# A change to a kernel

A Trainium2 kernel in raw Bass. Each change is traced through the code before it is run; then its result is given, and at the end why.

## The inputs

From the reference program:

~~~python
kernel_name = 'mk_macaron_d1_jaxref_r4_a3cb0b'
~~~

The reference program's inputs, by name, type and shape:

~~~text
L0_attn_x: float32 [2, 2048, 256]
L0_attn_Wq: float32 [256, 256]
L0_attn_bq: float32 [256]
L0_attn_Wk: float32 [256, 1024]
L0_attn_bk: float32 [1024]
L0_attn_Wv: float32 [256, 1024]
L0_attn_bv: float32 [1024]
L0_attn_Wo: float32 [1024, 256]
L0_attn_bo: float32 [256]
L0_attn_Wc: float32 [16, 64]
L0_ffn_W_r: float32 [256, 256]
L0_ffn_W_k: float32 [256, 256]
L0_ffn_W_v: float32 [256, 256]
L0_ffn_mu_r: float32 [256]
L0_ffn_mu_k: float32 [256]
~~~

## The kernel

This version passes the check below. Parts that the changes do not touch are left out, as marked.

~~~python
import concourse.bass as bass
from concourse import mybir
from contextlib import ExitStack
def macaron_block(nc, x, out, ffn_wr, ffn_wk, ffn_wv, mu_r, mu_k, wq, bq, wk_t, bk, wc_t, wv, bv, wo, bo,
                  qk_scratch, shift_scratch, den_scratch, rden_scratch):
    fp32, bf16, i32 = mybir.dt.float32, mybir.dt.bfloat16, mybir.dt.int32
    ALU, ACT, AX = mybir.AluOpType, mybir.ActivationFunctionType, mybir.AxisListType
    P = 128
    C = wq.shape[2]
    BATCH = qk_scratch.shape[0]
    T = x.shape[0] // BATCH
    KT = C // P
    CH = 512
    NCH = T // CH
    BPC = CH // P
    NBLK = T // P
    HEADS, LAT = 16, 64
    HD = C // HEADS
    PAIRS = HEADS // 2
    PRODUCTS = ((0, 0), (0, 1), (0, 2), (1, 0), (1, 1), (2, 0))
    QROWS = len(PRODUCTS) * HD + 1
    SCALE = LAT ** -0.5
    EPS = 1e-5
    SAFE = 35.0 / SCALE
    MARGIN = 1.01
    MASKED = -3.0e38
    UNITS = []
# ... lines 28 to 30 left out
    NU = len(UNITS)
    FIRST = [u for u in range(NU) if u == 0 or UNITS[u - 1][0] != UNITS[u][0]]
    LAST = [u for u in range(NU) if u == NU - 1 or UNITS[u + 1][0] != UNITS[u][0]]
    DIAG = [sum(UNITS[v][3] for v in range(u)) for u in range(NU)]
    NDIAG = NCH * BPC
    NP_BUF = 4
    PV_LAG = 3
    GROUPS = NCH // 2
    assert NU % NP_BUF == 0 and NU % 2 == 0
    ctx = ExitStack()
    with ctx:
        def sb(name, shape, dt=fp32):
            return ctx.enter_context(nc.sbuf_tensor(name, shape, dt))
        def sem(name):
            return ctx.enter_context(nc.semaphore(name))
        w_r, w_k, w_v = sb("w_r", [P, KT, C]), sb("w_k", [P, KT, C]), sb("w_v", [P, KT, C])
        mur, muk = sb("mur", [P, KT]), sb("muk", [P, KT])
        w_q, b_q = sb("w_q", [P, KT, C]), sb("b_q", [P, KT])
        w_kc, b_kc = sb("w_kc", [P, KT, C]), sb("b_kc", [P, KT])
# ... lines 50 to 52 left out
        wc_pair = sb("wc_pair", [P, 2 * HD])
# ... lines 54 to 66 left out
        ks = [sb(f"ks{i}", [P, 2, T], bf16) for i in range(2)]
# ... lines 68 to 73 left out
        def view(t, k, n, shape):
            flat = t[:].rearrange("p a b -> p (a b)")[:, 2 * k:2 * (k + n)].bitcast(fp32)
            return flat.rearrange("p (a b) -> p a b", a=shape[0])
        W = CH * KT
# ... lines 78 to 80 left out
        diff = view(ks[1], 0, W, (KT, CH))
# ... lines 82 to 95 left out
        wk_raw = slots[:].rearrange("p a b -> p (a b)")[:, 0:PAIRS * C].rearrange("p (a b) -> p a b", a=PAIRS)
        pa, pb, pc, pd = (ctx.enter_context(nc.psum_tensor(n, [P, 2, CH], fp32)) for n in ("pa", "pb", "pc", "pd"))
        scores = [pa, pb]
        banks = [t[:, i, :] for t in (pa, pb, pc, pd) for i in range(2)]
        w_loaded, wc_zeroed, wc_loaded, wk_loaded = sem("w_loaded"), sem("wc_zeroed"), sem("wc_loaded"), sem("wk_loaded")
        attn_w_loaded = sem("attn_w_loaded")
        consts_set, ident_set, kc_done, kc_copied = sem("consts_set"), sem("ident_set"), sem("kc_done"), sem("kc_copied")
# ... lines 103 to 111 left out
        ffn_made, ffn_read, ffn_added = sem("ffn_made"), sem("ffn_read"), sem("ffn_added")
        q_made, kp_made, v_made = sem("q_made"), sem("kp_made"), sem("v_made")
        q_copied, kp_copied, squares = sem("q_copied"), sem("kp_copied"), sem("squares")
        v_stored, q_split, k_split = sem("v_stored"), sem("q_split"), sem("k_split")
        q_saved, k_saved = sem("q_saved"), sem("k_saved")
# ... lines 117 to 121 left out
        ones_rows = sem("ones_rows")
# ... lines 123 to 126 left out
        y_scaled, bo_added, o_made, o_added = sem("y_scaled"), sem("bo_added"), sem("o_made"), sem("o_added")
        g_loaded, g_scored, g_read, g_max, g_sent, g_step = (
            sem("g_loaded"), sem("g_scored"), sem("g_read"), sem("g_max"), sem("g_sent"), sem("g_step"))
        LN_TURNS, FFN_TURNS = 3 * NCH, 2 * NCH
        V_TILES = NBLK * HEADS * LAT // CH
        def ln(b, st, c):
            return b * LN_TURNS + (st * NCH + c)
        def ff(b, w, c):
            return b * FFN_TURNS + (w * NCH + c)
        def the_pair_before(pp):
            return nc.s_assert_within(pp * 2 - 1, 0, PAIRS - 1,
                                      skip_runtime_bounds_check_because="the first turn is left out")
        def wait_alone(eng, s, count):
            eng.wait_ge(s, count)
            eng.sem_inc(waited, 1)
        G_TURNS, G_STEPS = 2 * NBLK, 4
# ... lines 143 to 146 left out
        def g_turn(b, p, i):
            return (b * PAIRS + p) * G_TURNS + i
        O_BANKS = 6
        LOADS = 16 * (2 * len(PRODUCTS) + 2)
        block = ctx.enter_context(nc.Block())
        @block.sync
        def _(sp):
            for s, n in ((q_saved, 16), (k_saved, 16), (g_sent, 16), (den_sent, 48)):
                sp.sem_inc(s, n)
            def load_x0(c):
                rows = x[c * CH:(c + 1) * CH, :].rearrange("(n p) c -> p n c", p=P)
                sp.dma_start(x_sb[:, c * BPC:(c + 1) * BPC, :], rows).then_inc(x_loaded[c], 16)
            load_x0(0)
            sp.dma_start(wk_raw, wk_t).then_inc(wk_loaded, 16)
            sp.dma_start(b_k_raw[:], bk).then_inc(wk_loaded, 16)
            sp.wait_ge(wc_zeroed, 1)
            for i in range(2):
                sp.dma_start(wc_pair[i * LAT:(i + 1) * LAT, i * HD:(i + 1) * HD], wc_t).then_inc(wc_loaded, 16)
            for dst, src in ((mur, mu_r), (muk, mu_k), (w_r, ffn_wr), (w_k, ffn_wk), (w_v, ffn_wv)):
                sp.dma_start(dst[:], src).then_inc(w_loaded, 16)
            for c in range(1, NCH):
                load_x0(c)
            for dst, src in ((w_q, wq), (b_q, bq), (w_val, wv), (w_o, wo)):
                sp.dma_start(dst[:], src).then_inc(attn_w_loaded, 16)
            sp.dma_start(b_val[:], bv.to_broadcast([P, HEADS * LAT])).then_inc(attn_w_loaded, 16)
            sp.dma_start(b_o[:], bo.to_broadcast([P, C])).then_inc(attn_w_loaded, 16)
            def part_rows(b, p, what, part):
                src = qk_scratch[b, what, part, bass.ds(p * (2 * HD), 2 * HD), :]
                return src.rearrange("(h d) t -> d h t", h=2)
            def load_pair(b, p, par):
                for s, (qp, kp) in enumerate(PRODUCTS):
                    rows = slice(s * HD, (s + 1) * HD)
                    sp.dma_start(qs[par][rows, :, :], part_rows(b, p, 0, qp)).then_inc(pair_loaded[par], 16)
                    sp.dma_start(ks[par][rows, :, :], part_rows(b, p, 1, kp)).then_inc(pair_loaded[par], 16)
                src = shift_scratch[b, bass.ds(p * 2, 2), :].rearrange("(o h) t -> o h t", o=1)
                sp.dma_start(qs[par][QROWS - 1:QROWS, :, :], src).then_inc(pair_loaded[par], 16)
                sp.dma_start(vb[par][:].rearrange("p a b -> p (a b)"),
                             slots[:, bass.ds(p, 1), :].rearrange("p o n -> p (o n)")).then_inc(pair_loaded[par], 16)
# ... lines 185 to 198 left out
            def load_x(row, c):
                rows = x[bass.ds(row * T + c * CH, CH), :].rearrange("(n p) c -> p n c", p=P)
                sp.dma_start(x_sb[:, c * BPC:(c + 1) * BPC, :], rows).then_inc(x_loaded[c], 16)
            with sp.Fori(0, BATCH) as b:
                for c in range(NCH):
                    for what, parts, split, saved in ((0, q_parts, q_split, q_saved), (1, k_parts, k_split, k_saved)):
                        sp.wait_ge(split, b * NCH + (c + 1))
                        dst = qk_scratch[b, what, :, :, c * CH:(c + 1) * CH].rearrange("s (f p) t -> p (s f) t", p=P)
                        sp.dma_start(dst, parts.rearrange("p s f t -> p (s f) t")).then_inc(saved, 16)
                sp.wait_ge(shift_ready, b + 1)
                sp.dma_start(shift_scratch[b], shift).then_inc(shift_saved, 16)
                wait_alone(sp, q_saved, b * (16 * NCH) + 16 * NCH + 16)
                wait_alone(sp, k_saved, b * (16 * NCH) + 16 * NCH + 16)
                wait_alone(sp, shift_saved, b * 16 + 16)
                wait_alone(sp, xnt_made, ln(b, 2, 0))
                wait_alone(sp, flag_ready, b + 1)
                general = sp.value_load(flag[0:1, 0:1], min_val=0, max_val=HEADS)
                with sp.If(general > 0):
                    with sp.Fori(0, PAIRS) as p:
                        for s, (qp, kp) in enumerate(PRODUCTS):
                            rows = slice(s * HD, (s + 1) * HD)
                            sp.dma_start(qs[0][rows, :, :], part_rows(b, p, 0, qp)).then_inc(g_loaded, 16)
                            sp.dma_start(ks[0][rows, :, :], part_rows(b, p, 1, kp)).then_inc(g_loaded, 16)
                        sp.wait_ge(g_max, b * PAIRS + p + 1)
                        dst = shift_scratch[b, bass.ds(p * 2, 2), :].rearrange("h (n p) -> p h n", p=P)
                        with nc.allow_non_contiguous_dma(reason="a column of maxima becomes a row"):
                            sp.dma_start(dst, g_shift[:]).then_inc(g_sent, 16)
                        wait_alone(sp, g_sent, (b * PAIRS + p) * 16 + 32)
                with sp.Else():
# ... lines 228 to 242 left out
                for c in range(NCH):
                    sp.wait_ge(ffn_added, ff(b, 1, c) + 1)
                    rows = out[bass.ds(b * T + c * CH, CH), :].rearrange("(n p) c -> p n c", p=P)
                    sp.dma_start(rows, x_sb[:, c * BPC:(c + 1) * BPC, :]).then_inc(out_stored[c], 16)
                    wait_alone(sp, out_stored[c], b * 16 + 16)
                    with sp.If(b < BATCH - 1):
                        row = nc.s_assert_within(b + 1, 0, BATCH - 1,
                                                 skip_runtime_bounds_check_because="the last row is left out")
                        load_x(row, c)
            sp.wait_ge(rden_back, 32 * PAIRS * BATCH)
        @block.tensor
        def _(pe):
            mm = nc.tensor.matmul
            def transposes(b, st, c):
                pe.wait_ge(xn_ready, ln(b, st, c) + 1)
                pe.wait_ge(xnt_copied, ln(b, st, c) + 1)
                for ft in range(KT):
                    for i in range(BPC):
                        last = nc.tensor.transpose(pa[:, ft, i * P:(i + 1) * P], xn[c % 2][:, i, ft * P:(ft + 1) * P],
                                                   ident[:])
                last.then_inc(xnt_made, 1)
            def ffn(b, w):
                for c in range(NCH):
                    pe.wait_ge(mixed, ff(b, w, c) + 1 + 1)
                    pe.wait_ge(gate_ready, ff(b, w, c) + 1)
                    if w == 1 and c == 0:
                        pe.wait_ge(o_added, b * NBLK + NBLK)
                    for i in range(BPC):
                        for kt in range(KT):
                            last = mm(pc[:, i // 2, (i % 2) * C:(i % 2 + 1) * C], x_r[c % 2][:, kt, i * P:(i + 1) * P],
                                      w_r[:, kt, :], start=kt == 0, stop=kt == KT - 1)
                    last.then_inc(gate_made, 1)
                    pe.wait_ge(k_relu, ff(b, w, c) + 1)
                    for mt in range(KT):
                        for kt in range(KT):
                            last = mm(pb[:, mt, :], w_k[:, kt, mt * P:(mt + 1) * P], x_k[c % 2][:, kt, :],
                                      start=kt == 0, stop=kt == KT - 1)
                    last.then_inc(k_made, 1)
                    if c + 2 < NCH:
                        transposes(b, 2 * w, c + 2)
                    elif w == 0:
                        transposes(b, 1, c + 2 - NCH)
                    pe.wait_ge(kact_ready, ff(b, w, c) + 1)
                    pe.wait_ge(ffn_read, ff(b, w, c) + 1)
                    for i in range(BPC):
                        for kt in range(KT):
                            last = mm(pd[:, i // 2, (i % 2) * C:(i % 2 + 1) * C], kact[c % 2][:, kt, i * P:(i + 1) * P],
                                      w_v[:, kt, :], start=kt == 0, stop=kt == KT - 1)
                    last.then_inc(ffn_made, 1)
            def value_tile(b, half, c, i):
                tile = half * NBLK + c * BPC + i
                if tile >= 2:
                    pe.wait_ge(v_stored, b * V_TILES + (tile - 1))
                for kt in range(KT):
                    last = mm(pd[:, tile % 2, :], xt[c][:, kt, i * P:(i + 1) * P],
                              w_val[:, kt, half * CH:(half + 1) * CH], start=kt == 0, stop=kt == KT - 1)
                last.then_inc(v_made, 1)
            def projections(b):
                for c in range(NCH):
                    turn = b * NCH + c
                    pe.wait_ge(xnt_copied, ln(b, 1, c) + 1 + 1)
                    if c == 0:
                        pe.wait_ge(k_relu, ff(b, 0, NCH - 1) + 1 + 1)
                        pe.wait_ge(gate_ready, ff(b, 0, NCH - 1) + 1 + 1)
                    else:
                        pe.wait_ge(norms_read, turn)
                    for dst, wt, made in ((pb, w_q, q_made), (pc, w_kc, kp_made)):
                        if dst is pc and c > 0:
                            pe.wait_ge(kp_copied, turn)
                        for mt in range(KT):
                            for kt in range(KT):
                                last = mm(dst[:, mt, :], wt[:, kt, mt * P:(mt + 1) * P], xt[c][:, kt, :],
                                          start=kt == 0, stop=kt == KT - 1)
                        last.then_inc(made, 1)
                    if c == 0:
                        pe.wait_ge(ffn_read, ff(b, 0, NCH - 1) + 1 + 1)
                    for i in range(BPC):
                        value_tile(b, 0, c, i)
                    if c + 2 < NCH:
                        transposes(b, 1, c + 2)
                    pe.wait_ge(squares, turn * 2 + 2)
                    for what in range(2):
                        for ft in range(KT):
                            last = mm(pb[0:HEADS, what, :], head_rows[:, ft, :], sq[what][:, ft, :],
                                      start=ft == 0, stop=ft == KT - 1)
                    last.then_inc(norms_made, 1)
                for c in range(NCH):
                    for i in range(BPC):
                        value_tile(b, 1, c, i)
                    if c == 0:
                        pe.wait_ge(over_ready, b + 1)
                        wait_alone(pe, norms_read, (b + 1) * NCH)
                        mm(pb[0:1, 0, 0:1], over[:], ones[0:HEADS, 0:1], start=True, stop=True)\
                            .then_inc(over_counted, 1)
            def score(n, par, u):
                c, j, off, _ = UNITS[u]
                pe.wait_ge(exped, n * NU + (u + 1))
                for h in range(2):
                    last = mm(scores[u % 2][:, h, off:], ks[par][0:QROWS, h, j * P:(j + 1) * P],
                              qs[par][0:QROWS, h, c * CH + off:(c + 1) * CH], start=True, stop=True)
                last.then_inc(scored, 1)
            def value(n, par, u):
                c, j, off, diag = UNITS[u]
                if u in FIRST:
                    pe.wait_ge(y_copied, n * NCH + (c + 1))
                if diag:
                    pe.wait_ge(masked, n * NDIAG + (DIAG[u] + 1))
                else:
                    pe.wait_ge(exped, n * NU + (u + 2 + 1))
                for h in range(2):
                    last = mm(pc[h * LAT:(h + 1) * LAT, c % 2, off:], vb[par][:, j, h * LAT:(h + 1) * LAT],
                              probs[u % NP_BUF][:, h, off:], start=u in FIRST, stop=u in LAST)
                last.then_inc(valued, 1)
            def denominators(n, g):
                last_unit = LAST[2 * g + 1]
                pe.wait_ge(summed, n * NU + (last_unit + NP_BUF + 1))
                pe.wait_ge(den_copied, n * GROUPS + (g + 1))
                for r in range(4):
                    last = mm(pd[32 * r:32 * (r + 1), g, :], ones[:], acc[2 * g + r // 2][:, r % 2, :],
                              start=True, stop=True)
                last.then_inc(den_made, 1)
            pe.wait_ge(wk_loaded, 32)
            pe.wait_ge(wc_loaded, 32)
            pe.wait_ge(ident_set, 1)
            pe.sem_inc(valued, NP_BUF)
            pe.sem_inc(den_made, GROUPS)
            for p in range(PAIRS):
                for ct in range(KT):
                    mm(pa[:, ct, p * 2 * HD:(p + 1) * 2 * HD], wk_raw[:, p, ct * P:(ct + 1) * P], wc_pair[:],
                       start=True, stop=True)
            per = P // (2 * HD)
            for p in range(PAIRS):
                r = p % per
                last = mm(pb[32 * r:32 * (r + 1), 0, p // per:p // per + 1], wc_pair[:], b_k_raw[:, p:p + 1],
                          start=True, stop=True)
            last.then_inc(kc_done, 1)
            pe.wait_ge(w_loaded, 16 * 5)
            pe.wait_ge(consts_set, 3)
            pe.wait_ge(kc_copied, 2)
            with pe.Fori(0, BATCH) as b:
                for c in range(2):
                    transposes(b, 0, c)
                ffn(b, 0)
                pe.wait_ge(attn_w_loaded, 16 * 6)
                projections(b)
                wait_alone(pe, flag_ready, b + 1)
                general = pe.value_load(flag[0:1, 0:1], min_val=0, max_val=HEADS)
                with pe.If(general > 0):
# ... lines 391 to 402 left out
                with pe.Else():
                    pe.sem_inc(g_scored, PAIRS * G_TURNS)
                wait_alone(pe, ones_rows, b * 2 + 2)
                def arrived(n_half, par):
                    pe.wait_ge(pair_loaded[par], n_half * LOADS + LOADS)
# ... lines 408 to 437 left out
                for first in range(0, NBLK, O_BANKS):
                    blks = range(first, min(first + O_BANKS, NBLK))
                    for p in range(PAIRS):
                        if first == 0:
                            pe.wait_ge(y_scaled, b * PAIRS + (p + 1) + 1)
                        for blk in blks:
                            if p == 0 and first > 0:
                                pe.wait_ge(o_added, b * NBLK + (blk - O_BANKS + 1))
                            last = mm(banks[2 + blk % O_BANKS][:, 0:C], slots[:, p, blk * P:(blk + 1) * P],
                                      w_o[:, p, :], start=p == 0, stop=p == PAIRS - 1)
# ... lines 448 to 453 left out
        def _(act):
            A = nc.scalar.activation
            def copy_xnt(b, st, c):
                act.wait_ge(xnt_made, ln(b, st, c) + 1)
                act.wait_ge(mixed, ff(b, st // 2, c) + 1 if st != 1 else ff(b, 1, 0) + 1)
                dst = xt[c] if st == 1 else xnt[c % 2][:, :, 1:CH + 1]
                A(dst, pa[:], ACT.Copy).then_inc(xnt_copied, 1)
            def ffn(b, w):
                for c in range(NCH):
                    act.wait_ge(gate_made, ff(b, w, c) + 1)
                    if c >= 2:
                        act.wait_ge(ffn_read, ff(b, w, c - 1) + 1)
                    A(gate[c % 2].rearrange("p (a b) c -> p a (b c)", a=2), pc[:], ACT.Sigmoid).then_inc(gate_ready, 1)
                    act.wait_ge(k_made, ff(b, w, c) + 1)
                    if c >= 2:
                        act.wait_ge(ffn_made, ff(b, w, c - 1))
                    A(kact[c % 2][:], pb[:], ACT.Relu).then_inc(k_relu, 1)
                    act.wait_ge(k_relu, ff(b, w, c) + 1 + 1)
                    A(kact[c % 2][:], kact[c % 2][:], ACT.Square).then_inc(kact_ready, 1)
                    if c + 2 < NCH:
                        copy_xnt(b, 2 * w, c + 2)
                    elif w == 0:
                        copy_xnt(b, 1, c + 2 - NCH)
            def y_copy(n, p, c):
                act.wait_ge(valued, n * NU + (LAST[c] + NP_BUF + 1))
                dst = slots[:, bass.ds(p, 1), c * CH:(c + 1) * CH].rearrange("p o n -> p (o n)")
                A(dst, pc[:, c % 2, :], ACT.Copy).then_inc(y_copied, 1)
            def den_copy(n, g):
                act.wait_ge(den_made, n * GROUPS + (g + GROUPS + 1))
                act.wait_ge(den_sent, n * (16 * GROUPS) + 48)
                A(den[:, g, :], pd[:, g, :], ACT.Copy).then_inc(den_copied, 1)
            for s in (xnt_copied, gate_ready, k_relu):
                act.sem_inc(s, 1)
            act.sem_inc(exped, 2)
            act.sem_inc(y_copied, 2)
            act.sem_inc(den_copied, 2)
            act.wait_ge(kc_done, 1)
            A(w_kc[:], pa[:, :, 0:C], ACT.Copy).then_inc(kc_copied, 1)
            A(b_kc[:], pb[:, 0, 0:KT], ACT.Copy).then_inc(kc_copied, 1)
            act.wait_ge(kc_copied, 2)
            with act.Fori(0, BATCH) as b:
                for c in range(2):
                    copy_xnt(b, 0, c)
                ffn(b, 0)
                act.wait_ge(attn_w_loaded, 16 * 6)
                for c in range(NCH):
                    turn = b * NCH + c
                    for what, (src, dst, bias, made, copied) in enumerate(((pb, qf, b_q, q_made, q_copied),
                                                                           (pc, kf, b_kc, kp_made, kp_copied))):
                        act.wait_ge(made, turn + 1)
                        if c > 0:
                            act.wait_ge((q_split, k_split)[what], turn)
                        for mt in range(KT):
                            last = A(dst[:, mt, :], src[:, mt, :], ACT.Identity, bias=bias[:, mt:mt + 1])
# ... lines 508 to 510 left out
                    else:
                        act.wait_ge(ffn_read, ff(b, 1, 0) + 1)
                    for what, (src, copied) in enumerate(((qf, q_copied), (kf, kp_copied))):
                        act.wait_ge(copied, turn + 1)
                        A(sq[what], src, ACT.Square).then_inc(squares, 1)
                    if c + 2 < NCH:
                        copy_xnt(b, 1, c + 2)
# ... lines 518 to 550 left out
        def _(pool):
            g = nc.gpsimd
            g.memset(wc_pair[:], 0.0).then_inc(wc_zeroed, 1)
            pool.sem_inc(y_scaled, 1)
            g.memset(ident[:], 0.0).then_inc(pool_step, 1)
            g.memset(ones[:], 1.0).then_inc(consts_set, 1)
            g.memset(eps_half[:], -0.5).then_inc(pool_step, 1)
            g.memset(head_rows[:], 1.0).then_inc(pool_step, 1)
            g.memset(tri[:], 0.0).then_inc(pool_step, 1)
            pool.wait_ge(pool_step, 4)
            g.affine_select(out=ident[:], in_=ident[:], compare_op=ALU.not_equal, fill=1.0, base=0,
                            pattern=[[-1, P]], channel_multiplier=1).then_inc(ident_set, 1)
            g.affine_select(out=tri[:], in_=tri[:], compare_op=ALU.is_ge, fill=MASKED, base=0,
                            pattern=[[-1, P]], channel_multiplier=1).then_inc(consts_set, 1)
            hr = head_rows[:]
            g.affine_select(out=hr, in_=hr, compare_op=ALU.is_ge, fill=0.0, base=0,
                            pattern=[[P, KT], [-HD, HEADS]], channel_multiplier=1).then_inc(pool_step, 1)
            pool.wait_ge(pool_step, 5)
            g.affine_select(out=hr, in_=hr, compare_op=ALU.is_ge, fill=0.0, base=HD - 1,
                            pattern=[[-P, KT], [HD, HEADS]], channel_multiplier=-1).then_inc(consts_set, 1)
            def ln_power(b, st, c):
                turn = ln(b, st, c)
                wait_alone(pool, stats_ready, turn + 1)
                g.tensor_scalar(rstd[:, c % 2, :], mv[:, c % 2, :, 1], EPS, None, ALU.add).then_inc(pool_step, 1)
                pool.wait_ge(pool_step, turn + 6)
                g.tensor_tensor(rstd[:, c % 2, :], rstd[:, c % 2, :], eps_half[:], ALU.pow).then_inc(rstd_ready, 1)
            with pool.Fori(0, BATCH) as b:
                for st in range(2):
                    for c in range(NCH):
                        ln_power(b, st, c)
                pool.wait_ge(xn_ready, ln(b, 1, NCH - 1) + 1)
                pool.wait_ge(attn_w_loaded, 16 * 6)
                for i in range(NBLK):
                    g.tensor_tensor(x_sb[:, i, :], x_sb[:, i, :], b_o[:], ALU.add).then_inc(bo_added, 1)
                def scale_y(n, p):
                    pool.wait_ge(rden_back, n * 32 + 32)
                    pool.wait_ge(y_copied, n * NCH + (NCH + 2))
                    y = slots[:, bass.ds(p, 1), :].rearrange("p o n -> p (o n)")
                    g.tensor_tensor(y, y, rden[:].rearrange("p a b -> p (a b)"), ALU.mult).then_inc(y_scaled, 1)
                with pool.Fori(0, PAIRS // 2) as pp:
                    n0 = b * PAIRS + pp * 2
                    for par in range(2):
                        for u, (c, j, off, diag) in enumerate(UNITS):
                            if diag:
                                wait_alone(pool, exped, (n0 + par) * NU + (u + 3))
                                tile = probs[u % NP_BUF][:, :, off:off + P]
                                g.affine_select(out=tile, in_=tile, compare_op=ALU.is_ge, fill=0.0, base=0,
                                                pattern=[[0, 2], [1, P]], channel_multiplier=-1).then_inc(masked, 1)
                            if u == LAST[2]:
                                if par == 0:
                                    with pool.If(pp > 0):
                                        scale_y(n0 - 1, the_pair_before(pp))
                                else:
                                    scale_y(n0, pp * 2)
                scale_y(b * PAIRS + (PAIRS - 1), PAIRS - 1)
                for c in range(NCH):
                    ln_power(b, 2, c)
        @block.vector
        def _(dve):
            v = nc.vector
            count = [0]
            def link(b, ins, alone=False):
                count[0] += 1
                ins.then_inc(dve_step, 1)
                (wait_alone if alone else type(dve).wait_ge)(dve, dve_step, b * STEPS + count[0])
            def ln_stats(b, st, c):
                if st == 0:
                    dve.wait_ge(x_loaded[c], b * 16 + 16)
                elif st == 1:
                    dve.wait_ge(ffn_added, ff(b, 0, c) + 1)
                else:
                    dve.wait_ge(o_added, b * NBLK + (c + 1) * BPC)
                for i in range(BPC):
                    last = v.bn_stats(stats[:, c % 2, i, :], x_sb[:, c * BPC + i, :])
                link(b, last, alone=True)
                for i in range(BPC):
                    last = v.bn_aggr(mv[:, c % 2, i, :], stats[:, c % 2, i, :])
                last.then_inc(stats_ready, 1)
            def ln_apply(b, st, c):
                turn = ln(b, st, c)
                dve.wait_ge(rstd_ready, turn + 1)
                if c >= 2 or st > 0:
                    dve.wait_ge(xnt_made, turn - 1)
                for i in range(BPC):
                    last = v.tensor_scalar(xn[c % 2][:, i, :], x_sb[:, c * BPC + i, :], mv[:, c % 2, i, 0:1],
                                           rstd[:, c % 2, i:i + 1], ALU.subtract, ALU.mult)
                last.then_inc(xn_ready, 1)
            def mix(b, w, c):
                cur, old = xnt[c % 2], xnt[(c + 1) % 2]
                dve.wait_ge(xnt_copied, ln(b, 2 * w, c) + 1 + 1)
                if c == 0:
                    link(b, v.memset(cur[:, :, 0:1], 0.0))
                else:
                    link(b, v.tensor_copy(cur[:, :, 0:1], old[:, :, CH:CH + 1]))
                if c >= 2:
                    dve.wait_ge(k_made, ff(b, w, c - 1))
                link(b, v.tensor_tensor(diff, cur[:, :, 1:CH + 1], cur[:, :, 0:CH], ALU.subtract))
                for dst, mu in ((x_r, mur), (x_k, muk)):
                    for kt in range(KT):
                        last = v.scalar_tensor_tensor(dst[c % 2][:, kt, :], diff[:, kt, :], mu[:, kt:kt + 1],
                                                      cur[:, kt, 0:CH], ALU.mult, ALU.add)
                last.then_inc(mixed, 1)
            def add_ffn(b, w, c):
                dve.wait_ge(ffn_made, ff(b, w, c) + 1)
                dve.wait_ge(gate_ready, ff(b, w, c) + 1 + 1)
                if c > 0:
                    dve.wait_ge(ffn_added, ff(b, w, c))
                v.scalar_tensor_tensor(prod, pd[:].rearrange("p a (b c) -> p (a b) c", c=C), 0.5,
                                       gate[c % 2], ALU.mult, ALU.mult).then_inc(ffn_read, 1)
                dve.wait_ge(ffn_read, ff(b, w, c) + 1 + 1)
                xc = x_sb[:, c * BPC:(c + 1) * BPC, :]
                ins = v.tensor_tensor(xc, xc, prod, ALU.add)
                ins.then_inc(ffn_added, 1)
            def ffn(b, w):
                mix(b, w, 0)
                for c in range(NCH):
                    ahead = (2 * w, c + 2) if c + 2 < NCH else (1, c + 2 - NCH) if w == 0 else None
                    if ahead:
                        ln_stats(b, *ahead)
                    if c + 1 < NCH:
                        mix(b, w, c + 1)
                    if ahead:
                        ln_apply(b, *ahead)
                    add_ffn(b, w, c)
            def store_v(b, half, c, i):
                tile, blk, per = half * NBLK + c * BPC + i, c * BPC + i, PAIRS // 2
                dve.wait_ge(v_made, b * V_TILES + (tile + 1))
                dst = slots[:, half * per:(half + 1) * per, blk * P:(blk + 1) * P]
                v.tensor_tensor(dst, pd[:, tile % 2, :].rearrange("p (a b) -> p a b", a=per),
                                b_val[:, half * CH:(half + 1) * CH].rearrange("p (a b) -> p a b", a=per),
                                ALU.add).then_inc(v_stored, 1)
            dve.wait_ge(w_loaded, 16 * 5)
            dve.wait_ge(consts_set, 3)
            dve.sem_inc(summed, NP_BUF)
            for s in (ffn_read, mixed, g_read):
                dve.sem_inc(s, 1)
            with dve.Fori(0, BATCH) as b:
                for c in range(2):
                    ln_stats(b, 0, c)
                    ln_apply(b, 0, c)
                ffn(b, 0)
                dve.wait_ge(attn_w_loaded, 16 * 6)
                for c in range(NCH):
                    turn = b * NCH + c
                    if c + 2 < NCH:
                        ln_stats(b, 1, c + 2)
                        ln_apply(b, 1, c + 2)
                    for what, (src, parts, copied, saved, split) in enumerate((
                            (qf, q_parts, q_copied, q_saved, q_split), (kf, k_parts, kp_copied, k_saved, k_split))):
                        dve.wait_ge(copied, turn + 1)
                        dve.wait_ge(saved, turn * 16 + 16)
                        link(b, v.tensor_copy(parts[:, 0], src))
                        link(b, v.tensor_tensor(rest[what][:], src, parts[:, 0], ALU.subtract))
                        store_v(b, 0, c, 2 * what)
                        link(b, v.tensor_copy(parts[:, 1], rest[what][:]))
                        v.tensor_tensor(parts[:, 2], rest[what][:], parts[:, 1], ALU.subtract).then_inc(split, 1)
                        store_v(b, 0, c, 2 * what + 1)
                    dve.wait_ge(norms_made, turn + 1)
                    v.tensor_copy(qnorm[:, c * CH:(c + 1) * CH], pb[0:HEADS, 0, :])
                    v.tensor_reduce(kmax4[:, c:c + 1], pb[0:HEADS, 1, :], AX.X, ALU.max).then_inc(norms_read, 1)
                dve.wait_ge(norms_read, (b + 1) * NCH)
                v.tensor_reduce(kmax[:], kmax4[:], AX.X, ALU.max).then_inc(bound_inputs, 1)
                for i in range(2):
                    store_v(b, 1, 0, i)
                dve.wait_ge(bound_ready, b + 1)
                v.tensor_scalar(shift, qnorm, -MARGIN, None, ALU.mult).then_inc(shift_ready, 1)
                link(b, v.tensor_reduce(kmax4[:, 0:1], qnorm, AX.X, ALU.max))
                v.tensor_scalar(over[:], kmax4[:, 0:1], SAFE, None, ALU.is_gt).then_inc(over_ready, 1)
                for i in range(2, BPC):
                    store_v(b, 1, 0, i)
                dve.wait_ge(over_counted, b + 1)
                v.tensor_copy(flag[:], pb[0:1, 0, 0:1]).then_inc(flag_ready, 1)
                dve.wait_ge(k_saved, b * (16 * NCH) + 16 * NCH + 16)
                dve.wait_ge(q_saved, b * (16 * NCH) + 16 * NCH + 16)
                for i in range(2):
                    v.memset(ks[i][QROWS - 1:QROWS, :, :], 1.0).then_inc(ones_rows, 1)
                wait_alone(dve, flag_ready, b + 1)
                for c in range(1, NCH):
                    for i in range(BPC):
                        store_v(b, 1, c, i)
                general = dve.value_load(flag[0:1, 0:1], min_val=0, max_val=HEADS)
                with dve.If(general > 0):
# ... lines 733 to 738 left out
                            def g_link(ins, step):
                                ins.then_inc(g_step, 1)
                                dve.wait_ge(g_step, turn * G_STEPS + step)
# ... lines 742 to 758 left out
                def invert(n):
                    dve.wait_ge(den_back, n * 16 + 16)
                    v.reciprocal(rden_c[:], den_c[:]).then_inc(rden_made, 1)
# ... lines 762 to 783 left out
                invert(b * PAIRS + (PAIRS - 1))
                dve.wait_ge(bo_added, (b + 1) * NBLK)
                for blk in range(NBLK):
                    dve.wait_ge(o_made, b * NBLK + (blk + 1))
                    v.tensor_tensor(x_sb[:, blk, :], x_sb[:, blk, :], banks[2 + blk % O_BANKS][:, 0:C],
                                    ALU.add).then_inc(o_added, 1)
                    if blk in (O_BANKS - 1, 2 * O_BANKS - 1):
                        c = blk // O_BANKS
                        ln_stats(b, 2, c)
                        ln_apply(b, 2, c)
                ffn(b, 1)
            assert count[0] == STEPS, count[0]
STEPS = 53
_IN = ["x", "ffn_wr", "ffn_wk", "ffn_wv", "mu_r", "mu_k", "wq", "bq", "wk_t", "bk", "wc_t", "wv", "bv", "wo", "bo"]
def _layout(inputs):
    import numpy as np
    a = {k.removeprefix("L0_"): np.asarray(v) for k, v in inputs.items()}
    def rows(w, n=128):
        return np.ascontiguousarray(w.reshape(-1, n, w.shape[-1]).transpose(1, 0, 2))
    def cols(v, n=128):
        return np.ascontiguousarray(v.reshape(-1, n).T)
    return {
        "x": a["attn_x"].reshape(-1, a["attn_x"].shape[-1]),
        "ffn_wr": rows(a["ffn_W_r"].T), "ffn_wk": rows(a["ffn_W_k"].T), "ffn_wv": rows(a["ffn_W_v"].T),
        "mu_r": cols(a["ffn_mu_r"]), "mu_k": cols(a["ffn_mu_k"]),
        "wq": rows(a["attn_Wq"]), "bq": cols(a["attn_bq"]),
        "wk_t": rows(a["attn_Wk"].T), "bk": cols(a["attn_bk"]), "wc_t": np.ascontiguousarray(a["attn_Wc"].T),
        "wv": rows(a["attn_Wv"]), "bv": a["attn_bv"].reshape(1, -1), "wo": rows(a["attn_Wo"]),
        "bo": a["attn_bo"].reshape(1, -1),
    }
def kernel(**inputs):
# ... lines 815 to 821 left out
    ins = [nc.dram_tensor(f"in_{k}", arrays[f"in_{k}"].shape, mybir.dt.from_np(arrays[f"in_{k}"].dtype),
                          kind="ExternalInput").ap() for k in _IN]
    out = nc.dram_tensor("out", (batch * t, c), mybir.dt.float32, kind="ExternalOutput").ap()
    qk = nc.dram_tensor("qk_scratch", (batch, 2, 3, c, t), mybir.dt.bfloat16, kind="Internal").ap()
    shift = nc.dram_tensor("shift_scratch", (batch, heads, t), mybir.dt.bfloat16, kind="Internal").ap()
    den = nc.dram_tensor("den_scratch", (2, 4, 512), mybir.dt.float32, kind="Internal").ap()
    rden = nc.dram_tensor("rden_scratch", (2, 4, 512), mybir.dt.float32, kind="Internal").ap()
# ... lines 829 to 832 left out
~~~

## The check

Each version is built for the chip and then run in the instruction-level simulator with its race detector on. The run must end, and the outputs must be finite and agree with the reference within bounds. A version can fail by a data race, a semaphore race, a deadlock, NaN or inf, wrong values, a read of memory that it has not written, or a refusal by the build. The simulator fills memory that was never written with NaN and refuses most reads of bytes that still belong to an earlier tile.

## Change 1, to the kernel above

~~~diff
--- before.py
+++ after.py
@@ -263,6 +263,9 @@
                 last.then_inc(xnt_made, 1)
             def ffn(b, w):
                 for c in range(NCH):
+                    if w == 1 and c == NCH - 1:
+                        with pe.If(b < BATCH - 1):
+                            transposes(b + 1, 0, 0)
                     pe.wait_ge(mixed, ff(b, w, c) + 1 + 1)
                     pe.wait_ge(gate_ready, ff(b, w, c) + 1)
                     if w == 1 and c == 0:
@@ -282,6 +285,9 @@
                         transposes(b, 2 * w, c + 2)
                     elif w == 0:
                         transposes(b, 1, c + 2 - NCH)
+                    elif c == NCH - 1:
+                        with pe.If(b < BATCH - 1):
+                            transposes(b + 1, 0, 1)
                     pe.wait_ge(kact_ready, ff(b, w, c) + 1)
                     pe.wait_ge(ffn_read, ff(b, w, c) + 1)
                     for i in range(BPC):
@@ -306,7 +312,7 @@
                         pe.wait_ge(gate_ready, ff(b, 0, NCH - 1) + 1 + 1)
                     else:
                         pe.wait_ge(norms_read, turn)
-                    for dst, wt, made in ((pb, w_q, q_made), (pc, w_kc, kp_made)):
+                    for what, (dst, wt, made) in enumerate(((pb, w_q, q_made), (pc, w_kc, kp_made))):
                         if dst is pc and c > 0:
                             pe.wait_ge(kp_copied, turn)
                         for mt in range(KT):
@@ -314,10 +320,10 @@
                                 last = mm(dst[:, mt, :], wt[:, kt, mt * P:(mt + 1) * P], xt[c][:, kt, :],
                                           start=kt == 0, stop=kt == KT - 1)
                         last.then_inc(made, 1)
-                    if c == 0:
-                        pe.wait_ge(ffn_read, ff(b, 0, NCH - 1) + 1 + 1)
-                    for i in range(BPC):
-                        value_tile(b, 0, c, i)
+                        if c == 0 and what == 0:
+                            pe.wait_ge(ffn_read, ff(b, 0, NCH - 1) + 1 + 1)
+                        for i in range(2):
+                            value_tile(b, 0, c, 2 * what + i)
                     if c + 2 < NCH:
                         transposes(b, 1, c + 2)
                     pe.wait_ge(squares, turn * 2 + 2)
@@ -361,14 +367,15 @@
                     last = mm(pd[32 * r:32 * (r + 1), g, :], ones[:], acc[2 * g + r // 2][:, r % 2, :],
                               start=True, stop=True)
                 last.then_inc(den_made, 1)
-            pe.wait_ge(wk_loaded, 32)
-            pe.wait_ge(wc_loaded, 32)
             pe.wait_ge(ident_set, 1)
             pe.sem_inc(valued, NP_BUF)
             pe.sem_inc(den_made, GROUPS)
+            transposes(0, 0, 0)
+            pe.wait_ge(wk_loaded, 32)
+            pe.wait_ge(wc_loaded, 32)
             for p in range(PAIRS):
                 for ct in range(KT):
-                    mm(pa[:, ct, p * 2 * HD:(p + 1) * 2 * HD], wk_raw[:, p, ct * P:(ct + 1) * P], wc_pair[:],
+                    mm(pc[:, ct, p * 2 * HD:(p + 1) * 2 * HD], wk_raw[:, p, ct * P:(ct + 1) * P], wc_pair[:],
                        start=True, stop=True)
             per = P // (2 * HD)
             for p in range(PAIRS):
@@ -378,10 +385,9 @@
             last.then_inc(kc_done, 1)
             pe.wait_ge(w_loaded, 16 * 5)
             pe.wait_ge(consts_set, 3)
+            transposes(0, 0, 1)
             pe.wait_ge(kc_copied, 2)
             with pe.Fori(0, BATCH) as b:
-                for c in range(2):
-                    transposes(b, 0, c)
                 ffn(b, 0)
                 pe.wait_ge(attn_w_loaded, 16 * 6)
                 projections(b)
@@ -460,6 +466,9 @@
                 A(dst, pa[:], ACT.Copy).then_inc(xnt_copied, 1)
             def ffn(b, w):
                 for c in range(NCH):
+                    if w == 1 and c == NCH - 1:
+                        with act.If(b < BATCH - 1):
+                            copy_xnt(b + 1, 0, 0)
                     act.wait_ge(gate_made, ff(b, w, c) + 1)
                     if c >= 2:
                         act.wait_ge(ffn_read, ff(b, w, c - 1) + 1)
@@ -474,6 +483,9 @@
                         copy_xnt(b, 2 * w, c + 2)
                     elif w == 0:
                         copy_xnt(b, 1, c + 2 - NCH)
+                    elif c == NCH - 1:
+                        with act.If(b < BATCH - 1):
+                            copy_xnt(b + 1, 0, 1)
             def y_copy(n, p, c):
                 act.wait_ge(valued, n * NU + (LAST[c] + NP_BUF + 1))
                 dst = slots[:, bass.ds(p, 1), c * CH:(c + 1) * CH].rearrange("p o n -> p (o n)")
@@ -487,13 +499,13 @@
             act.sem_inc(exped, 2)
             act.sem_inc(y_copied, 2)
             act.sem_inc(den_copied, 2)
+            copy_xnt(0, 0, 0)
             act.wait_ge(kc_done, 1)
-            A(w_kc[:], pa[:, :, 0:C], ACT.Copy).then_inc(kc_copied, 1)
+            A(w_kc[:], pc[:, :, 0:C], ACT.Copy).then_inc(kc_copied, 1)
             A(b_kc[:], pb[:, 0, 0:KT], ACT.Copy).then_inc(kc_copied, 1)
             act.wait_ge(kc_copied, 2)
+            copy_xnt(0, 0, 1)
             with act.Fori(0, BATCH) as b:
-                for c in range(2):
-                    copy_xnt(b, 0, c)
                 ffn(b, 0)
                 act.wait_ge(attn_w_loaded, 16 * 6)
                 for c in range(NCH):
@@ -574,14 +586,22 @@
                 g.tensor_scalar(rstd[:, c % 2, :], mv[:, c % 2, :, 1], EPS, None, ALU.add).then_inc(pool_step, 1)
                 pool.wait_ge(pool_step, turn + 6)
                 g.tensor_tensor(rstd[:, c % 2, :], rstd[:, c % 2, :], eps_half[:], ALU.pow).then_inc(rstd_ready, 1)
+            for c in range(2):
+                ln_power(0, 0, c)
             with pool.Fori(0, BATCH) as b:
                 for st in range(2):
-                    for c in range(NCH):
+                    for c in range(2 if st == 0 else 0, NCH):
                         ln_power(b, st, c)
                 pool.wait_ge(xn_ready, ln(b, 1, NCH - 1) + 1)
                 pool.wait_ge(attn_w_loaded, 16 * 6)
                 for i in range(NBLK):
                     g.tensor_tensor(x_sb[:, i, :], x_sb[:, i, :], b_o[:], ALU.add).then_inc(bo_added, 1)
+                wait_alone(pool, k_saved, b * (16 * NCH) + 16 * NCH + 16)
+                wait_alone(pool, q_saved, b * (16 * NCH) + 16 * NCH + 16)
+                wait_alone(pool, bo_added, (b + 1) * NBLK)
+                for i in range(2):
+                    g.memset(ks[i][QROWS - 1:QROWS, :, :], 1.0).then_inc(ones_rows, 1)
+                    wait_alone(pool, ones_rows, b * 2 + (i + 1))
                 def scale_y(n, p):
                     pool.wait_ge(rden_back, n * 32 + 32)
                     pool.wait_ge(y_copied, n * NCH + (NCH + 2))
@@ -605,6 +625,9 @@
                 scale_y(b * PAIRS + (PAIRS - 1), PAIRS - 1)
                 for c in range(NCH):
                     ln_power(b, 2, c)
+                with pool.If(b < BATCH - 1):
+                    for c in range(2):
+                        ln_power(b + 1, 0, c)
         @block.vector
         def _(dve):
             v = nc.vector
@@ -613,7 +636,7 @@
                 count[0] += 1
                 ins.then_inc(dve_step, 1)
                 (wait_alone if alone else type(dve).wait_ge)(dve, dve_step, b * STEPS + count[0])
-            def ln_stats(b, st, c):
+            def ln_stats(b, st, c, ahead=False):
                 if st == 0:
                     dve.wait_ge(x_loaded[c], b * 16 + 16)
                 elif st == 1:
@@ -622,7 +645,7 @@
                     dve.wait_ge(o_added, b * NBLK + (c + 1) * BPC)
                 for i in range(BPC):
                     last = v.bn_stats(stats[:, c % 2, i, :], x_sb[:, c * BPC + i, :])
-                link(b, last, alone=True)
+                link(b - 1 if ahead else b, last, alone=True)
                 for i in range(BPC):
                     last = v.bn_aggr(mv[:, c % 2, i, :], stats[:, c % 2, i, :])
                 last.then_inc(stats_ready, 1)
@@ -635,16 +658,17 @@
                     last = v.tensor_scalar(xn[c % 2][:, i, :], x_sb[:, c * BPC + i, :], mv[:, c % 2, i, 0:1],
                                            rstd[:, c % 2, i:i + 1], ALU.subtract, ALU.mult)
                 last.then_inc(xn_ready, 1)
-            def mix(b, w, c):
+            def mix(b, w, c, ahead=False):
                 cur, old = xnt[c % 2], xnt[(c + 1) % 2]
+                now = b - 1 if ahead else b
                 dve.wait_ge(xnt_copied, ln(b, 2 * w, c) + 1 + 1)
                 if c == 0:
-                    link(b, v.memset(cur[:, :, 0:1], 0.0))
+                    link(now, v.memset(cur[:, :, 0:1], 0.0))
                 else:
-                    link(b, v.tensor_copy(cur[:, :, 0:1], old[:, :, CH:CH + 1]))
-                if c >= 2:
+                    link(now, v.tensor_copy(cur[:, :, 0:1], old[:, :, CH:CH + 1]))
+                if c >= 2 or ahead:
                     dve.wait_ge(k_made, ff(b, w, c - 1))
-                link(b, v.tensor_tensor(diff, cur[:, :, 1:CH + 1], cur[:, :, 0:CH], ALU.subtract))
+                link(now, v.tensor_tensor(diff, cur[:, :, 1:CH + 1], cur[:, :, 0:CH], ALU.subtract))
                 for dst, mu in ((x_r, mur), (x_k, muk)):
                     for kt in range(KT):
                         last = v.scalar_tensor_tensor(dst[c % 2][:, kt, :], diff[:, kt, :], mu[:, kt:kt + 1],
@@ -661,16 +685,23 @@
                 xc = x_sb[:, c * BPC:(c + 1) * BPC, :]
                 ins = v.tensor_tensor(xc, xc, prod, ALU.add)
                 ins.then_inc(ffn_added, 1)
+            def normalise(b, st, c, ahead=False):
+                ln_stats(b, st, c, ahead)
+                ln_apply(b, st, c)
             def ffn(b, w):
-                mix(b, w, 0)
-                for c in range(NCH):
-                    ahead = (2 * w, c + 2) if c + 2 < NCH else (1, c + 2 - NCH) if w == 0 else None
-                    if ahead:
-                        ln_stats(b, *ahead)
+                normalise(b, 2 * w, 2)
+                for c in range(NCH):
                     if c + 1 < NCH:
                         mix(b, w, c + 1)
-                    if ahead:
-                        ln_apply(b, *ahead)
+                    if c + 3 < NCH:
+                        normalise(b, 2 * w, c + 3)
+                    elif w == 0:
+                        normalise(b, 1, c + 3 - NCH)
+                    elif c >= 2:
+                        with dve.If(b < BATCH - 1):
+                            normalise(b + 1, 0, c - 2, ahead=True)
+                            if c == NCH - 1:
+                                mix(b + 1, 0, 0, ahead=True)
                     add_ffn(b, w, c)
             def store_v(b, half, c, i):
                 tile, blk, per = half * NBLK + c * BPC + i, c * BPC + i, PAIRS // 2
@@ -684,27 +715,27 @@
             dve.sem_inc(summed, NP_BUF)
             for s in (ffn_read, mixed, g_read):
                 dve.sem_inc(s, 1)
+            normalise(0, 0, 0)
+            mix(0, 0, 0)
+            normalise(0, 0, 1)
+            lead = count[0]
             with dve.Fori(0, BATCH) as b:
-                for c in range(2):
-                    ln_stats(b, 0, c)
-                    ln_apply(b, 0, c)
                 ffn(b, 0)
                 dve.wait_ge(attn_w_loaded, 16 * 6)
                 for c in range(NCH):
                     turn = b * NCH + c
-                    if c + 2 < NCH:
-                        ln_stats(b, 1, c + 2)
-                        ln_apply(b, 1, c + 2)
+                    if c == 0:
+                        normalise(b, 1, NCH - 1)
                     for what, (src, parts, copied, saved, split) in enumerate((
                             (qf, q_parts, q_copied, q_saved, q_split), (kf, k_parts, kp_copied, k_saved, k_split))):
                         dve.wait_ge(copied, turn + 1)
                         dve.wait_ge(saved, turn * 16 + 16)
                         link(b, v.tensor_copy(parts[:, 0], src))
                         link(b, v.tensor_tensor(rest[what][:], src, parts[:, 0], ALU.subtract))
-                        store_v(b, 0, c, 2 * what)
                         link(b, v.tensor_copy(parts[:, 1], rest[what][:]))
                         v.tensor_tensor(parts[:, 2], rest[what][:], parts[:, 1], ALU.subtract).then_inc(split, 1)
-                        store_v(b, 0, c, 2 * what + 1)
+                        for i in range(2):
+                            store_v(b, 0, c, 2 * what + i)
                     dve.wait_ge(norms_made, turn + 1)
                     v.tensor_copy(qnorm[:, c * CH:(c + 1) * CH], pb[0:HEADS, 0, :])
                     v.tensor_reduce(kmax4[:, c:c + 1], pb[0:HEADS, 1, :], AX.X, ALU.max).then_inc(norms_read, 1)
@@ -720,10 +751,6 @@
                     store_v(b, 1, 0, i)
                 dve.wait_ge(over_counted, b + 1)
                 v.tensor_copy(flag[:], pb[0:1, 0, 0:1]).then_inc(flag_ready, 1)
-                dve.wait_ge(k_saved, b * (16 * NCH) + 16 * NCH + 16)
-                dve.wait_ge(q_saved, b * (16 * NCH) + 16 * NCH + 16)
-                for i in range(2):
-                    v.memset(ks[i][QROWS - 1:QROWS, :, :], 1.0).then_inc(ones_rows, 1)
                 wait_alone(dve, flag_ready, b + 1)
                 for c in range(1, NCH):
                     for i in range(BPC):
@@ -788,11 +815,11 @@
                     v.tensor_tensor(x_sb[:, blk, :], x_sb[:, blk, :], banks[2 + blk % O_BANKS][:, 0:C],
                                     ALU.add).then_inc(o_added, 1)
                     if blk in (O_BANKS - 1, 2 * O_BANKS - 1):
-                        c = blk // O_BANKS
-                        ln_stats(b, 2, c)
-                        ln_apply(b, 2, c)
+                        normalise(b, 2, blk // O_BANKS)
+                    if blk == 2 * O_BANKS - 1:
+                        mix(b, 1, 0)
                 ffn(b, 1)
-            assert count[0] == STEPS, count[0]
+            assert count[0] == STEPS + lead, count[0] - lead
 STEPS = 53
 _IN = ["x", "ffn_wr", "ffn_wk", "ffn_wv", "mu_r", "mu_k", "wq", "bq", "wk_t", "bk", "wc_t", "wv", "bv", "wo", "bo"]
 def _layout(inputs):
~~~

### Trace

1. The hunks in order.
- PE `ffn`: under `pe.If(b < BATCH - 1)`, `transposes(b + 1, 0, 0)` opens c=3 of w=1 and `transposes(b + 1, 0, 1)` follows its `k_made` (pa, xn, xnt_made).
- PE `projections`: value tiles 0,1 follow the q matmul, 2,3 the k matmul (pd, v_made).
- PE prologue: `transposes(0,0,0)` and `(0,0,1)` leave the loop; the key fold moves from pa to pc.
- ACT: matching `copy_xnt` moves; `w_kc` is read from pc.
- Pool: `ln_power` for the first two chunks is hoisted and repeated ahead; the ones rows of `ks` (`ones_rows`) move here from DVE.
- DVE: `ahead` arguments, `normalise`, `ffn` reordered, splits before stores, `mix(b,1,0)` inside the output loop, `lead` in the assert.

2. Sizes. The printed views imply KT=2, CH=512, and T=2048 gives NCH=4, NBLK=16. Thus C=256, HD=16, QROWS=97; the ones row is partition 96. ln has 12 turns per row of the batch, ff 8.

3. Prologue: can it lock? DVE waits for weights and constants, increments `mixed` to 1, then applies chunk 0 with Pool's hoisted `ln_power(0,0,0)`. Pool has done five `pool_step` increments, so turn 0 waits for 6. PE's `transposes(0,0,0)` needs xn_ready 1 and xnt_copied 1; ACT adds the latter before `copy_xnt(0,0,0)`. That copy needs xnt_made 1 and mixed 1. `mix(0,0,0)` then needs xnt_copied 2 and raises mixed to 2. ACT meanwhile waits for kc_done; PE reaches the fold without needing anything later from ACT. `transposes(0,0,1)` needs xn_ready 2 and xnt_copied 2; `copy_xnt(0,0,1)` needs mixed 2. The chain runs through.

4. Is pa or pc touched by two engines in the prologue? Transposes use pa, the fold pc and pb, with ACT reading pc and pb after `kc_done`. PE's next pc write, the gate, is behind `pe.wait_ge(kc_copied, 2)`. The second transpose rewrites pa only after xnt_copied 2, the first copy. No overlap remains. The fold columns end at 8*32=256, within one bank; each matmul starts and stops alone in its columns.

5. `dve_step` numbering. Prologue links: 1+2+1=4, so lead=4. Per loop body: twelve normalisations, eight mixes of two, 4*2*3 split links and one for kmax4: 12+16+24+1=53. The first in-loop link waits for b*53+5, matching four prologue increments. Ahead calls pass b+1 for the other semaphores but `b - 1 if ahead` for links, giving b*53+count again. On the last row the `If` skips four links; are any links later? At c=2 `mix(b,1,3)` precedes the `If`, and `add_ffn` has none, so nothing waits on the missing four. The assert equals 57.

6. ffn w=0 on DVE: normalise (0,2); c=0 mix 1, (0,3); c=1 mix 2, (1,0); c=2 mix 3, (1,1); c=3 (1,2); then (1,3) in projections. Stage-1 chunk c needs `ffn_added` for chunk c: chunk 0 was added in trip 0, read in trip 1; chunk 2 in trip 2, read in trip 3. Could (1,2) in trip 3 block? It needs xnt_made of (1,0), issued by PE in trip 2 after k_made. That transpose needs xnt_copied of (0,3), and ACT's later copy of (1,0) needs mixed b*8+5, supplied by mix 3. PE reaches it without `add_ffn(3)`. Pool handles turns in this same order.

7. Missing wait in `ln_apply` for `c < 2` with st=0: does the ahead call overwrite xn still being transposed? At w=1, c=2, xn[0] last held (2,2), whose transposes PE issued in trip 0. DVE has already passed `dve.wait_ge(ffn_made, ...)` for trips 0 and 1, and the Trainium skill's TensorE page has matmuls complete in program order. For xn[1], (2,3) was transposed in trip 1, behind the trip-2 ffn_made. Both are covered.

8. x reload. Ahead chunk 0 at trip 2 waits x_loaded[0] at (b+1)*16+16. SP needs ffn_added of chunk 0, stores it, waits for out_stored, and loads. Chunk 0 was added in trip 0, chunk 1 in trip 1; both precede the DVE waits that need them.

9. `mix(b+1,0,0)` in trip 3. It waits for the ACT copy at the start of ACT trip 3, which requires mixed ff(b,1,3)+2, supplied by mix 3 in DVE trip 2. PE's transpose at trip-3 start requires xn_ready from DVE trip 2 and xnt_copied of (2,3). No dependence on DVE trip 3 yet. The x_k[0], x_r[0] overwrite is behind k_made b*8+7, which is trip 2's k matmul; its gate matmul came earlier. Trip 3 uses index 1. Then `copy_xnt(b+1,0,1)` needs the ahead mix, issued before `add_ffn(3)`. ACT emits kact_ready before that copy, so PE's value matmul can finish.

10. Projections. Tile 2 of c=0 needs v_stored 1. DVE stores tiles 0 and 1 after the q split, which needs only q_copied and q_saved. Tile 4 needs three stores, complete before norms_read of c=0. The ffn_read wait for pd now stands before tile 0 at what=0, so pd's previous reader is still covered. For c=0, q is in pb and k in pc, with ACT's drains gated by made counts.

11. Early `mix(b,1,0)` at blk=11: does it stall the output loop? PE's blocks 12 to 15 need at most o_added 10, and DVE has added 12. `copy_xnt(b,2,0)` needs mixed b*8+5, already true; copy (2,1) needs the new mix, which does not need it. diff sits in ks[1]; o_made 12 shows PE past all scores. The calls of `transposes(b,2,*)` and the views x_r, x_k are in lines left out, so overlap with slots read for blocks 12 to 15 cannot be excluded from print.

12. Ones rows on Pool. diff covers partition 96 of ks[1]; the last w=0 mix precedes the xn_ready wait Pool passes. The parts' DMA reads are covered by k_saved and q_saved at b*64+80, the initial 16 plus four full loads. Transposes of (1,3) precede kp_made of c=3, which precedes k_saved. Loaded rows 0..95 are disjoint, and PE waits ones_rows b*2+2 before scoring. What is no longer ordered? Previously the norm matmuls' reads of sq and ACT's last Square were finished through over_counted; k_saved alone does not imply them. If sq, qf or kf lay in ks, this would race. Their definitions are left out. The printed evidence leans elsewhere: ACT's first Square waits for ffn_read, the release of gate; the memset's old explicit waits name only the parts. Memset in SBUF starting at partition 96 is legal work for GpSimd.

13. Weighing: counters and cross-engine waits close on first, middle and last trips, with the last-row skips harmless. The riskiest new access is Pool's memset of ks, closed for the parts by `wait_alone(pool, k_saved, ...)` and its q twin, with sq placement unseen. If anything fails, a data race there or in the early mix is likeliest. The forecast is a pass.

Verdict before the run: it passes the check (chance of passing: 77 in 100).

### Result

The version passed the check.

## Why change 1 passed

A near version failed with a data race:

~~~text
RaceCondition: Serialization hazard (Pool instruction with Q7 core 6 writing SBUF partitions 96-111 then Pool instruction with Q7 core 0 writing SBUF partitions 96-111): the earlier instruction is Pool instruction #47 and engine Pool is only synchronized with Pool instructions through #31 when the current instruction issues; two Q7 cores both reading, or both writing, the same 16 SBUF partitions at the same time can corrupt data and hang the Pool engine (seen on trn2 hardware). Make the Pool engine wait for the earlier instruction's completion before it issues the current one.
Earlier instruction:
[cut]
~~~

From that version to this one:

~~~diff
--- before.py
+++ after.py
@@ -599,6 +599,8 @@
                 wait_alone(pool, k_saved, b * (16 * NCH) + 16 * NCH + 16)
                 wait_alone(pool, q_saved, b * (16 * NCH) + 16 * NCH + 16)
+                wait_alone(pool, bo_added, (b + 1) * NBLK)
                 for i in range(2):
                     g.memset(ks[i][QROWS - 1:QROWS, :, :], 1.0).then_inc(ones_rows, 1)
+                    wait_alone(pool, ones_rows, b * 2 + (i + 1))
                 def scale_y(n, p):
                     pool.wait_ge(rden_back, n * 32 + 32)
@@ -815,5 +817,6 @@
                     if blk in (O_BANKS - 1, 2 * O_BANKS - 1):
                         normalise(b, 2, blk // O_BANKS)
-                mix(b, 1, 0)
+                    if blk == 2 * O_BANKS - 1:
+                        mix(b, 1, 0)
                 ffn(b, 1)
             assert count[0] == STEPS + lead, count[0] - lead
~~~

The easiest place to break is the move of the `ks` ones-row memset from DVE to Pool. Its operand starts at partition 96, so Q7 core 0 writes partitions 96-111. The adds into `x_sb[:, i, :]` just before it start at partition 0, so there core 6 writes 96-111.

The message gives the deciding rule: two Q7 cores must not both read or both write the same 16 partitions at once. The Trainium skill's GPSIMD page supplies the reason: consecutive Pool instructions are no barrier between cores, and a wait on the completion semaphore is needed.

`wait_alone(pool, bo_added, (b + 1) * NBLK)` keeps it right, since all 16 adds have then completed. The near version lacked it. Its message has core 6, then core 0, with Pool synchronized through #31 and the earlier instruction #47: a gap of 16, the number of adds. The message's listing is cut, so the pair is likely the last add and the first memset.

`wait_alone(pool, ones_rows, b * 2 + (i + 1))` orders the reverse case, memset before later Pool work starting at partition 0; removing it alone is not run.

Before the change the memset was on DVE, so this pair of Pool instructions did not exist.

On a chip. No chip run of this version is shown, and a pass in the simulator leaves that open.

The trace in hindsight. Step 12 picked the right instruction but closed it with the `xn_ready`, `k_saved` and `q_saved` waits and PE's `ones_rows` wait, plus "legal work for GpSimd". It never set the memset beside the neighbouring Pool adds, nor cited Pool's own `bo_added` and `ones_rows` waits; step 13 repeats that closure.

Step 12 is false in "the initial 16 plus four full loads": the four increments of 16 come from SP saving `parts` to `qk_scratch`. The total b*64+80 recounts correctly, as do 4 and 53 links in step 5 and b*8+7 in step 9.

Steps 11 and 12 left doubts on left-out lines: the views of `x_r` and `x_k`, and where `sq`, `qf` and `kf` lie. The pass settles them for the simulator's run only.

To carry over. When a Pool compute instruction starting at a nonzero partition is added, map each operand's Q7 cores from its start partition and check for a completion wait between it and neighbouring Pool instructions on the same 16 partitions.
